# A change to a kernel

A Trainium2 kernel in raw Bass. Each change is traced through the code before it is run; then its result is given, and at the end why.

## The inputs

From the reference program:

~~~python
kernel_name = 'mk_hybrid_d1_jaxref_r8_90fca9'
~~~

The reference program's inputs, by name, type and shape:

~~~text
L0_attn_a_x: float32 [4, 1024, 128]
L0_attn_a_omega_proj_w: float32 [2016, 128]
L0_attn_a_omega_proj_b: float32 [2016]
L0_attn_a_omega_out_w: float32 [128, 64]
L0_attn_a_omega_out_b: float32 [128]
L0_attn_a_vq_proj_in_w: float32 [64, 128]
L0_attn_a_vq_proj_in_b: float32 [64]
L0_attn_a_vq_proj_out_w: float32 [128, 64]
L0_attn_a_vq_proj_out_b: float32 [128]
L0_attn_a_codebook: float32 [32, 64]
L0_attn_a_omega_mix: float32 []
L0_attn_a_vq_mix: float32 []
L0_attn_a_norm_w: float32 [128]
L0_attn_b_Wq: float32 [16, 8, 128]
L0_attn_b_bq: float32 [16, 8]
L0_attn_b_Wk: float32 [16, 8, 128]
L0_attn_b_bk: float32 [16, 8]
L0_attn_b_Wv: float32 [16, 8, 128]
L0_attn_b_bv: float32 [16, 8]
L0_attn_b_Wo: float32 [128, 128]
L0_attn_b_bo: float32 [128]
L0_ffn_router_w: float32 [8, 128]
L0_ffn_w1: float32 [8, 128, 256]
L0_ffn_w2: float32 [8, 256, 128]
~~~

## The kernel

This version passes the check below. Parts that the changes do not touch are left out, as marked.

~~~python
from contextlib import ExitStack
import concourse.bass as bass
from concourse import mybir
ALU = mybir.AluOpType
ACT = mybir.ActivationFunctionType
AX = mybir.AxisListType
F32 = mybir.dt.float32
F32R = mybir.dt.float32r
I32 = mybir.dt.int32
U32 = mybir.dt.uint32
SP, PE = mybir.EngineType.SP, mybir.EngineType.PE
P = 128
B, L, D = 4, 1024, 128
TPB = L // P
BLK = 512
NBLK = B * L // BLK
TPK = BLK // P
LNA = 4
RMS_GROUPS = ((0, 2), (2, 2), (4, 2), (6, 2))
OD = 64
VD, VC = 64, 32
E, HID = 8, 256
CH = HID // P
H, DH = 16, 8
HG = 4
NG = H // HG
# ... lines 27 to 29 left out
LN_EPS, RMS_EPS, NORM_EPS = 1e-5, 1e-6, 1e-12
RSQRT_MAGIC = 1597463007.0
OMEGA_HALF = OD * OD // 2
C_ID, C_NMQ, C_NMK, C_IOTA, C_ONE, C_END = 0, 128, 129, 130, 162, 163
# ... lines 34 to 103 left out
def hybrid_layer(nc, a, out):
    AR, DR = bank_order()
    ctx = ExitStack()
    with ctx:
        def sb(name, shape, dt=F32):
            return ctx.enter_context(nc.sbuf_tensor(name, shape, dt))
# ... lines 110 to 121 left out
        SC = sb("SC", [P, 4096])
        VH = sb("VH", [P, 2048])
        Vg = sb("Vg", [P, 2, TPB, HG, RB])
# ... lines 125 to 131 left out
        woT = sb("woT", [P, D])
# ... lines 133 to 136 left out
        cbb = sb("cbb", [P, D])
        small = sb("small", [P, 64])
        ones = sb("ones", [P, P])
        ones_r = sb("ones_r", [P, P], F32R)
        crow_r = sb("crow_r", [P, B * D], F32R)
        hb = sb("hb", [P, TPK, D])
        hbs = sb("hbs", [P, B, TPB, D])
        tri = sb("tri", [P, P])
        ident = cst[:, C_ID:C_ID + P]
# ... lines 146 to 158 left out
        hbA = w2f.rearrange("p (r t d) -> p r t d", r=LNA, d=D)
        par_buf = (VH[:], w2f)
# ... lines 161 to 176 left out
        xs = [nc.dram_tensor(f"xs{b}", (RT * P, D), F32, kind="Internal").ap() for b in range(B)]
        yd = [nc.dram_tensor(f"yd{b}", (RT * P, D), F32, kind="Internal").ap() for b in range(B)]
        wqf = Vg[:].rearrange("p a t j r -> p (a t j r)")[:, 0:2 * NG * P]
        st = sb("st", [P, LNA * TPK, 6])
        mv = sb("mv", [P, LNA * TPK, 2])
# ... lines 182 to 187 stand in the diff
        hsum = sb("hsum", [P, NBLK])
        hm = sb("hm", [P, B])
        lgT = sb("lgT", [E, BLK])
        lgb = sb("lgb", [P, TPB, E])
# ... lines 192 to 218 left out
        Ub = vgf[0:OD, 1024:1280].rearrange("p (b j) -> p b j", b=B)
        Nn = SC[0:OD, 1024:1280].rearrange("p (b j) -> p b j", b=B)
        Wout = vgf[0:OD, 1280:1408]
        Wouth = vgf[0:OD, 1408:1536]
# ... lines 223 to 225 left out
        code = vgf[0:VC, 1728:1792]
        coden = vgf[0:VC, 1792:1856]
# ... lines 228 to 231 left out
        row = lgT[0:1, :].rearrange("p (k d) -> p k d", k=4)
        cbrow = vgf[0:1, 1920:2048]
# ... lines 234 to 240 left out
        ssn = sb("ssn", [VC, 2])
# ... lines 242 to 250 left out
        bvc = sb("bvc", [P, 1])
        mix = small[:, 0:1]
        vqm = small[:, 1:2]
        six = ps("six", [P, 6, BLK])
        big, s1 = six[:, 0:4], six[:, 4:6]
        sm = six[:, 2:6].rearrange("p (r a) n -> p r (a n)", a=2)
        acc = ps("acc", [P, BLK])
        misc = ps("misc", [P, BLK])
# ... lines 259 to 266 stand in the diff
            "vq_ready", "crow_done", "crow_ready", "mg_ready", "cb_ready", "cbr_done", "cbr_taken", "cbb_done",
            "cbb_ready", "a2_done", "a2_sq", "t_ready", "x1_ready",
            "empty_ready", "emptied0", "emptied1", "emptied2", "emptied3", "tri_ready", "tri_step", "rows_ready", "rows_turned", "rows_stored",
            "lgs_done", "d2_ready", "ed2_ready", "both_ready", "rank_done", "dest_ready", "tw_ready",
# ... lines 271 to 274 left out
            "act_filled", "act_taken", "max_filled", "max_taken", "pv_done", "acc_stored",
            "qkp_done", "qkp_taken", "qk_split", "high_masked", "mx_ready", "pool_step", "mx_merged", "q_shifted", "qs_ready",
            "ot_done", "o_normed", "obt_done", "obt_stored", "wo_done", "x_added", "x_biased",
            "vg_ready", "out_stored", "mx_zeroed")}
# ... lines 279 to 284 stand in the diff
            return sum(LN_BLOCKS[1:kind]) + n + 1
        def sparse_index(f, b):
            return B * f + b
        def beside_index(f, b):
# ... lines 289 to 297 left out
        def ln_beside(kind, n):
            return sum(("ln", k, m) not in AR for k in range(kind + 1) for m in range(LN_BLOCKS[k])
                       if (k, m) <= (kind, n))
        def h_turned(kind, n):
            if ("ln", kind, n) in AR:
                return G_("act_filled"), AR["ln", kind, n] + 1
            return G_("lnt_done"), ln_beside(kind, n)
        def h_copied(kind, n):
            if ("ln", kind, n) in AR:
                return G_("act_taken"), AR["ln", kind, n] + 1
            return G_("ht_ready"), ln_beside(kind, n)
# ... lines 309 to 314 left out
        def bank_a1(n):
            return misc[:] if n % 2 == 0 else acc[:]
        def bank_a2(n):
            return six[:, n, :] if n < 6 else acc[:] if n == 6 else six[:, 3, :]
        line_bank, unit_bank = s1[:, 0, :], big[:, 2, :]
        def result_bank(n):
            return big[:, 3, :] if n % 2 else acc[:]
        def rows_bank(f, b):
            return six[:, 3, :] if f and b < 3 else misc[:]
        def route_bank(f, b):
            return six[:, 0, :] if f == 0 and b == 0 else s1[:, 1, :]
# ... lines 326 to 340 left out
        def _(sp):
            xv = a["x"].rearrange("b (p i) d -> p b (i d)", p=P)
            for b in range(B):
                sp.dma_start(x[:, b * L:(b + 1) * L], xv[:, b, :]).then_inc(x_loaded[b], 16)
                if b == 0:
                    sp.dma_start(cst[:], a["cst"]).then_inc(G_("cst_loaded"), 16)
            sp.dma_start(w_om, a["w_om"]).then_inc(G_("wom_loaded"), 16)
            for dst, src in ((Wout, a["woutT"]), (wpi, a["wpiT"]), (wpo, a["wpoT"]), (code, a["cb"]),
                             (row[0:1, 0, :], a["bpo"]), (row[0:1, 1, :], a["bout"]), (row[0:1, 2, :], a["bo"]),
                             (bpc[:], a["bpi"].rearrange("a n -> n a")), (bpb, a["bpi"].broadcast_to([B, VD])),
                             (mix, a["mix"].broadcast_to([P, 1])), (vqm, a["vqm"].broadcast_to([P, 1])),
                             (nwb[:], a["nw"].broadcast_to([P, D])), (bvc[:], a["bv"].rearrange("a n -> n a"))):
                sp.dma_start(dst, src).then_inc(G_("vq_loaded"), 16)
            for dst, src in ((wqf[:, 0:NG * P], a["wqs"]), (wqf[:, NG * P:2 * NG * P], a["wks"]),
                             (rwf[:], a["rwT"])):
                sp.dma_start(dst, src).then_inc(G_("wqk_loaded"), 16)
# ... lines 357 to 367 stand in the diff
                             ).then_inc(G_(f"emptied{b}"), 16)
            sp.wait_ge(G_("empty_ready"), 1)
            empty_lines(0)
            for hv in range(2):
                sp.wait_ge(G_("par_taken"), 4 * (hv + 1))
                for b in range(B):
                    sp.dma_start(Ub[hv * 32:(hv + 1) * 32, b, :],
                                 par_buf[hv][b:b + 1, :].rearrange("o (i j) -> o i j", j=OD)
                                 ).then_inc(G_("ub_loaded"), 16)
            sp.wait_ge(G_("ub_loaded"), 32 * B)
            sp.dma_start(w1s[:].rearrange("p (e h) -> p e h", e=E),
                         a["w1"].rearrange("e d h -> d e h")).then_inc(G_("w1_loaded"), 16)
            sp.dma_start(w2s[:], a["w2"].rearrange("e (c h) d -> h (e c) d", c=CH)).then_inc(G_("w2_loaded"), 16)
            for b in range(1, B):
                empty_lines(b)
            def load_lines(f, b):
                n = sparse_index(f, b)
                sp.wait_ge(G_(f"sent{b}"), 16 * SEND * (f + 1))
                if n >= 2:
                    sp.wait_ge(G_("lines_turned"), RGROUPS * (n - 1))
                for g in range(RGROUPS):
                    if n:
                        sp.wait_ge(G_(f"line{g}"), 16 * n)
                    if f and b == 0 and g == 0:
                        sp.wait_ge(G_("act_filled"), AR["exp", STEP1 - STEPS - 1, HG - 1] + 1)
                    if f and b == 0 and g == 4:
                        sp.wait_ge(G_("act_filled"), len(AR))
                    t = slice(TG * g, min(RT, TG * (g + 1)))
                    sp.dma_start(lines_in[b][:, t, :], xs[b].rearrange("(r p) d -> p r d", p=P)[:, t, :]
                                 ).then_inc(G_(f"line{g}"), 16)
            def keep_lines(f, b, g):
                n = RGROUPS * sparse_index(f, b) + g
                sp.wait_ge(G_("yg_stored"), n + 1)
                t = slice(TG * g, min(RT, TG * (g + 1)))
                sp.dma_start(yd[b].rearrange("(r p) d -> p r d", p=P)[:, t, :],
# ... lines 403 to 405 left out
            def store(b, u):
                sp.dma_start(ov[:, ds(b, 1), u, :], x[:, ds(b * L + u * BLK, BLK)]
# ... lines 408 to 416 left out
            for b in range(B):
                for u in range(2):
                    sp.wait_ge(G_("mixed"), mixed_count(1, b, u))
                    store(b, u)
            sp.wait_ge(G_("out_stored"), 16 * NBLK)
        @block.gpsimd
        def _(pl):
            pl.memset(ones[:], 1.0).then_inc(G_("fills_done"), 1)
            pl.memset(empty, 0.0).then_inc(G_("empty_ready"), 1)
            pl.wait_ge(G_("fills_done"), 1)
            pl.tensor_copy(ones_r[:], ones[:]).then_inc(G_("fills_done"), 1)
            pl.wait_ge(G_("cst_loaded"), 16)
            pl.wait_ge(G_("wqk_loaded"), 48)
# ... lines 430 to 465 left out
            def residual_add(n):
                pl.wait_ge(G_("t_ready"), n + 1)
                pl.tensor_tensor(x[:, n * BLK:(n + 1) * BLK], x[:, n * BLK:(n + 1) * BLK], tA[:, n % 2, :],
                                 ALU.add).then_inc(G_("x1_ready"), 1)
            def low_part(kind, n):
                pl.wait_ge(*h_copied(kind, n))
                pl.tensor_tensor(hTl[:, ds((n % 4) * BLK, BLK)], hf_block(n), hTh[:, ds((n % 4) * BLK, BLK)]
                                 .bitcast(F32), ALU.subtract).then_inc(G_("hlo_ready"), 1)
            def hf_block(n):
                return VH[:, ds(1024 + (n % 2) * BLK, BLK)]
            def early_rows(f, b):
                pl.wait_ge(G_("scale_ready"), 1)
                for c in range(TPB):
                    ins = pl.tensor_scalar(hbs[:, b, c, :], x[:, b * L + c * D:b * L + (c + 1) * D],
                                           mv[:, c, 0:1], rs[:, c:c + 1], ALU.subtract, ALU.mult)
# ... lines 481 to 483 left out
            for s, (hi, lo) in enumerate(((wqh, wql), (wkh, wkl))):
                pl.tensor_copy(hi[:], wq4[:, s]).then_inc(G_("wqk_split"), 1)
                pl.wait_ge(G_("wqk_split"), 2 * s + 1)
                pl.tensor_tensor(lo[:], wq4[:, s], hi[:].bitcast(F32), ALU.subtract).then_inc(G_("wqk_split"), 1)
# ... lines 488 to 490 left out
            for n in range(6, NBLK):
# ... lines 492 to 498 left out
            fetch_batch(0, 0)
            send(0, 3)
            fetch_start(0, 1)
# ... lines 502 to 508 stand in the diff
            def group_values(g):
                v = Vst.rearrange("p (t h d) -> p t h d", t=TPB, d=DH)[:, :, HG * g:HG * (g + 1), :]
                pl.tensor_tensor(Vg[:, g % 2, :, :, 0:DH], v, one.broadcast_to([P, TPB, HG, DH]), ALU.mult).then_inc(G_("vg_ready"), 1)
            def split_out(G, task):
# ... lines 513 to 518 left out
                pl.tensor_tensor(tr[:, task % 2, :], qf[:, task % 2, :], mask.broadcast_to([P, BLK]), ALU.mult
                                 ).then_inc(G_("high_masked"), 1)
                pl.wait_ge(G_("high_masked"), 4 * G + task + 1)
                pl.tensor_tensor(dst, qf[:, task % 2, :], tr[:, task % 2, :].bitcast(F32), ALU.add
# ... lines 523 to 525 left out
            def mix_results(b, u, k):
                pl.wait_ge(G_(f"back{b}{u}"), 16 * TPB)
                pl.wait_ge(G_("weights_ready"), b - 1)
                half = slice(TPK * u, TPK * (u + 1))
                y = lines_back[b][:, k, half, :]
                xh = x[:, ds(b * L + u * BLK, BLK)].rearrange("p (i d) -> p i d", d=D)
                mixing(pl.tensor_tensor(y, y, pw[:, b, k, half].rearrange("p (i o) -> p i o", o=1)
                                        .broadcast_to([P, TPK, D]), ALU.mult))
                ins = pl.tensor_tensor(xh, xh, y, ALU.add)
# ... lines 535 to 538 left out
            def minus_max(G, half):
# ... lines 540 to 543 left out
                link(pl.tensor_scalar(mh[:, :, :, 24].bitcast(F32R), mxc[:], -1.0, None, ALU.mult))
                link(pl.tensor_tensor(mxr[:], mxc[:], mh[:, :, :, 24], ALU.add))
                pl.tensor_scalar(mh[:, :, :, 25], mxr[:], -1.0, None, ALU.mult).then_inc(G_("mx_ready"), 1)
            def shift_queries(G, half):
                pl.wait_ge(*act_taken("turn", G, half))
                qh = Q[:, G % NG, half * BLK:(half + 1) * BLK]
                pl.tensor_tensor(qh, turned[:], qh.bitcast(F32), ALU.add).then_inc(G_("q_shifted"), 1)
# ... lines 551 to 604 left out
            for G in range(GROUPS):
# ... lines 606 to 640 left out
                if G == 0:
                    for i in range(6, TPB):
                        fetch(0, 3, i)
                    pl.wait_ge(G_("cbb_ready"), 1)
# ... lines 645 to 659 left out
        def _(act):
            def ht_out(kind, n, guard=None):
                act.wait_ge(*h_turned(kind, n))
                if guard is not None:
                    act.wait_ge(*guard)
                ring = ("ln", kind, n) in AR
                bank = act_banks[AR["ln", kind, n] % ACT_BANKS] if ring else misc[:]
# ... lines 667 to 676 stand in the diff
                    act.wait_ge(G_("a2_sq"), n)
                for i in range(TPK):
                    ins = act.activation(sqA[:, i * D:(i + 1) * D], bank_a2(n)[:, i * P:(i + 1) * P], ACT.Square,
                                         accum_out=ssq[:, n * TPK + i:n * TPK + i + 1])
                ins.then_inc(G_("a2_sq"), 1)
            bqs = small[:, 8:8 + NG]
            def proj_out(G, task):
# ... lines 684 to 687 left out
                bias = bqs[:, g:g + 1] if q else bqk[:, NG + g:NG + g + 1]
                if G == 0:
                    act.wait_ge(G_("qkp_done"), task + 1)
                    bank = misc[:]
                else:
                    bank = taken_bank("proj", G, task)
                act.activation(qf[:, q, :], bank, ACT.Identity, bias=bias, scale=DH ** -0.5 if q else 1.0
                               ).then_inc(G_("act_taken" if G else "qkp_taken"), 1)
            def lo_free(kind, n):
                return G_("hlo_ready"), low_count(kind, n) - 2
            def rows_out(f, b, u):
# ... lines 699 to 701 left out
                act.activation(hfs[:, u * BLK:(u + 1) * BLK], rows_bank(f, b), ACT.Copy).then_inc(G_("rows_stored"), 1)
# ... lines 703 to 705 left out
            def lines_out(f, b, g):
# ... lines 707 to 711 left out
                act.activation(hTs[:, n % 2, 0:w], line_bank[:, 0:w], ACT.Copy).then_inc(G_("lines_stored"), 1)
            def result_out(f, b, g):
# ... lines 714 to 718 left out
                act.activation(ys[:, n % 3, 0:w], result_bank(n)[:, 0:w], ACT.Copy).then_inc(G_("yg_stored"), 1)
# ... lines 720 to 743 left out
                        ht_out(2, (s - 33) // 3)
                    elif not f and s in (41, 43, 45, 46):
                        proj_out(0, (41, 43, 45, 46).index(s))
                result_out(f, B - 1, RGROUPS - 1)
# ... lines 748 to 753 stand in the diff
                second_weight(0, 0)
                for u in range(2):
                    rows_out(0, 1, u)
                second_weight(0, 1)
                act.wait_ge(G_("attw_loaded"), 64)
                act.activation(bqs, bqk[:, 0:NG], ACT.Copy, scale=DH ** -0.5).then_inc(G_("qs_ready"), 1)
                act.wait_ge(G_("qs_ready"), 1)
                act.wait_ge(G_("ub_loaded"), 32 * B)
# ... lines 762 to 766 left out
            def attention_end(e):
                if e in (2, 3):
                    act.wait_ge(G_("obt_done"), e - 1)
                    act.activation(oT2[:, (e - 2) * BLK:(e - 1) * BLK], misc[:], ACT.Copy).then_inc(G_("obt_stored"), 1)
# ... lines 771 to 775 left out
            def side_task(s):
# ... lines 777 to 779 left out
                if task[0] == "v":
                    if task[1] >= 2 and task[1] % 2 == 0:
                        act.wait_ge(G_("vg_ready"), 2 * task[1])
                    act.activation(Vst[:, (task[1] % 2) * BLK:(task[1] % 2 + 1) * BLK], taken_bank(*task), ACT.Copy
# ... lines 784 to 786 left out
                elif task[0] == "route":
                    act.activation(hfe[:, task[2] * BLK:(task[2] + 1) * BLK], taken_bank(*task), ACT.Copy
                                   ).then_inc(G_("act_taken"), 1)
                elif task[0] == "turn":
                    if 2 * task[1] + task[2]:
                        act.wait_ge(G_("q_shifted"), 2 * task[1] + task[2])
                    act.activation(turned[:], taken_bank(*task), ACT.Copy).then_inc(G_("act_taken"), 1)
                elif task[0] == "rows":
                    act.activation(oT2[:, task[2] * BLK:(task[2] + 1) * BLK], taken_bank(*task), ACT.Copy
# ... lines 796 to 798 left out
            def acc_out(i):
# ... lines 800 to 802 left out
                act.activation(accS, acc[:], ACT.Copy).then_inc(G_("acc_stored"), 1)
# ... lines 804 to 824 left out
        def _(dve):
            link = Chain(dve, G_("dve_step"))
            def rsqrt_guess(v, y):
                yi = y.bitcast(I32)
                link(dve.tensor_scalar(yi, v.bitcast(I32), 1, None, ALU.arith_shift_right))
                link(dve.tensor_scalar(yi, yi, -1.0, RSQRT_MAGIC, ALU.mult, ALU.add))
            def rsqrt_turn(v, y, t):
                link(dve.tensor_tensor(t, y, y, ALU.mult))
                link(dve.scalar_tensor_tensor(out=t, in0=t, scalar=-0.5, in1=v, op0=ALU.mult, op1=ALU.mult))
                link(dve.scalar_tensor_tensor(out=y, in0=t, scalar=1.5, in1=y, op0=ALU.add, op1=ALU.mult))
            def rsqrt(v, y, t):
# ... lines 836 to 852 stand in the diff
                    ins = dve.tensor_scalar(dst[:, i, :], x[:, ds(n * BLK + i * D, D)], mean[:, c, 0:1],
                                            scale[:, c:c + 1], ALU.subtract, ALU.mult)
                ins.then_inc(G_("h_ready"), 1)
# ... lines 856 to 869 stand in the diff
                return ap.broadcast_to([ap.shape[0], B, D])
# ... lines 871 to 908 stand in the diff
            link(dve.tensor_tensor(v4n[:], v4[:], v4[:], ALU.mult))
            link(dve.reduce_sum(ssn[0:B, 1:2], v4n[:], AX.X))
            rsqrt(ssn[:], rsn[:], ntn[:])
# ... lines 912 to 937 stand in the diff
            link(dve.tensor_tensor(crowf[0:1], s1[0:1, 0, :].rearrange("p (b d) -> p b d", b=B),
                                   over_b(row[0:1, 0:1, :]), ALU.add))
            link(dve.scalar_tensor_tensor(out=crowf[0:1], in0=crowf[0:1], scalar=vqm[0:1, :],
# ... lines 941 to 948 stand in the diff
                              crowr[0:1].bitcast(F32).rearrange("p (b d) -> p b d", b=B), ALU.subtract
                              ).then_inc(G_("crow_ready"), 1)
            for s in range(3):
                dve.wait_ge(G_("om_done"), s + 1)
                z = acc[0:OD, :].rearrange("p (b d) -> p b d", b=B)
                y = Mg[0:OD]
                if s == 0:
                    dve.scalar_tensor_tensor(out=y, in0=z, scalar=1.0 / 6.0, in1=over_b(Wouth.rearrange(
                        "p (o d) -> p o d", o=1)), op0=ALU.mult, op1=ALU.add).then_inc(G_("om_taken"), 1)
                elif s == 1:
                    dve.tensor_tensor(y, z, over_b(Wout.rearrange("p (o d) -> p o d", o=1)), ALU.add
                                      ).then_inc(G_("om_taken"), 1)
                else:
                    link(dve.tensor_tensor(y, z, over_b(Wout.rearrange("p (o d) -> p o d", o=1)), ALU.add))
            dve.scalar_tensor_tensor(out=Mg[0:OD], in0=Mg[0:OD], scalar=mix[0:OD, :], in1=over_b(idb[0:OD]),
                                     op0=ALU.mult, op1=ALU.add).then_inc(G_("mg_ready"), 1)
            def rms_norm(n, blocks):
                tiles = blocks * TPK
                dve.wait_ge(G_("a2_sq"), n + blocks)
                link(dve.tensor_scalar(ve[:, 0:tiles], ssq[:, n * TPK:n * TPK + tiles], 1.0 / D, RMS_EPS,
                                       ALU.mult, ALU.add))
                ln_rsqrt(tiles)
                for k in range(blocks):
                    if n + k >= 2:
                        dve.wait_ge(G_("x1_ready"), n + k - 1)
                    for i in range(TPK):
                        c = k * TPK + i
                        ins = dve.scalar_tensor_tensor(out=tA[:, k % 2, i * D:(i + 1) * D],
                                                       in0=bank_a2(n + k)[:, i * D:(i + 1) * D],
                                                       scalar=rs[:, c:c + 1], in1=nwb[:], op0=ALU.mult, op1=ALU.mult)
                    ins.then_inc(G_("t_ready"), 1)
            def rows_stats(b, u):
                for i in range(TPK):
                    c = TPK * u + i
                    ins = dve.bn_stats(st[:, c, :], x[:, b * L + c * D:b * L + (c + 1) * D])
                return ins
            def rows_spread(mean=mv[:, 0:TPB]):
                link(dve.memset(pad[:], 0.0))
                for c in range(TPB):
                    ins = dve.bn_aggr(mean[:, c, :], st[:, c, :])
                link(ins)
                link(dve.tensor_scalar(ve[:, 0:TPB], mean[:, :, 1], LN_EPS, None, ALU.add))
            def rows_scale():
                rows_spread()
                ln_rsqrt(TPB)
# ... lines 994 to 1010 left out
            def largest_two():
# ... lines 1012 to 1014 left out
                dve.tensor_tensor(d2[:], m8b[:, :, 1], m8b[:, :, 0], ALU.subtract).then_inc(G_("d2_ready"), 1)
# ... lines 1016 to 1160 left out
            def norm_pieces(b, i):
                if i == 0:
                    dve.wait_ge(G_("mixed"), mixed_count(0, b, 1))
                tiles = slice(TPB * b, TPB * (b + 1))
# ... lines 1165 to 1178 left out
            def attention_end(e):
                if e == 0:
                    dve.wait_ge(G_("ot_done"), 1)
                    normalise(8 * B - 1, misc[:]).then_inc(G_("o_normed"), 1)
                elif e in (3, 4):
                    dve.wait_ge(G_("wo_done"), e - 2)
                    add_output(B - 1, e - 3, misc[:]).then_inc(G_("x_added"), 1)
# ... lines 1186 to 1188 left out
            def maxima(s, i):
                t, th = divmod((s + AHEAD) % STEPS, 2)
                dst = mxp[:, th, t, 0:HG:HG - 1] if i else mxp[:, th, t, 1:HG - 1]
                dve.reduce_max(dst, taken_slot("max", s, i).rearrange("p (a n) -> p a n", a=2),
                               AX.X).then_inc(G_("max_taken"), 1)
# ... lines 1194 to 1229 left out
            def early_step(b, g, kk):
                if g == 1 and kk in (1, 4, 8, 9, 11, 15):
# ... lines 1232 to 1234 left out
                    scale_piece(b, k, mv[:, 0:TPB], rs[:, 0:TPB])
# ... lines 1236 to 1246 left out
                elif g == 3 and kk == 9:
                    dve.wait_ge(*max_taken("rank", b))
                    link(dve.tensor_scalar(tilesi[:], rankS[:, TPB * E:], float(P - 1), None, ALU.add))
                    link(dve.tensor_scalar(tilesi[:], tilesi[:], 7, None, ALU.arith_shift_right))
                    dve.tensor_copy(tilesf[:], tilesi[:]).then_inc(G_("tiles_ready"), 1)
            for s in range(STEP0, STEP1):
# ... lines 1253 to 1262 left out
                if 0 <= G < GROUPS - NG and g < 2 and kk == 6:
                    ln_norm(2, 2 * b + 2 + g)
                if (G, kk) in late_stats:
                    late, k = late_stats[G, kk]
                    dve.wait_ge(G_("pool_mixed"), 2 * late - 2)
                    tiles = slice(TPB * late, TPB * (late + 1))
                    scale_piece(late, k, mv2[:, tiles], rs2[:, tiles])
# ... lines 1270 to 1273 left out
            experts(1)
            for b in range(2, B):
                for u in range(2):
                    add_results(1, b, u)
# ... lines 1278 to 1284 stand in the diff
            pe.wait_ge(G_("cst_loaded"), 16)
# ... lines 1286 to 1303 stand in the diff
            pe.wait_ge(G_("wom_loaded"), 16)
            def omega_params(c):
                if c >= 4:
                    pe.wait_ge(G_("par_taken"), c - 3)
                pe.matmul(big[0:B, c % 4, :], hm[:], w_om[:, c * BLK:(c + 1) * BLK], start=True, stop=True
                          ).then_inc(G_("par_done"), 1)
            for c in range(4):
                omega_params(c)
            pe.wait_ge(G_("cn_ready"), 1)
            pe.transpose(s1[0:VD, 1, 0:VC], coden, ident[0:VC, 0:VC])
            pe.transpose(s1[0:VD, 1, VC:VC + B], v4n[:], ident[0:B, 0:B]).then_inc(G_("cnt_done"), 1)
            omega_params(4)
            omega_params(5)
            pe.wait_ge(G_("cnt_taken"), 1)
            pe.matmul(s1[0:B, 1, 64:64 + VC], vnT[:], cnT[:], start=True, stop=True).then_inc(G_("vsc_done"), 1)
            omega_params(6)
            omega_params(7)
            pe.wait_ge(G_("oh_ready"), 1)
            pe.transpose(s1[0:VC, 1, 128:128 + B], oh[:], ident[0:B, 0:B]).then_inc(G_("oht_done"), 1)
            pe.wait_ge(G_("oht_taken"), 1)
            pe.matmul(s1[0:VD, 1, 160:160 + B], code, ohT[:], start=True, stop=True).then_inc(G_("code_done"), 1)
            pe.wait_ge(G_("vq_ready"), 1)
            for b in range(B):
                ins = pe.matmul(s1[0:1, 0, b * D:(b + 1) * D], vqT[:, b:b + 1], wpo, start=True, stop=True)
            ins.then_inc(G_("crow_done"), 1)
            pe.wait_ge(G_("ub_loaded"), 32 * B)
            pe.wait_ge(G_("ht_ready"), NBLK)
            for b in range(B):
                ins = pe.transpose(misc[0:OD, b * OD:(b + 1) * OD], Ub[:, b, :], ident[0:OD, 0:OD])
            ins.then_inc(G_("ubt_done"), 1)
            def second_offset(n):
                pe.matmul(bank_a2(n).rearrange("p (t d) -> p t d", d=D), ones_r[:],
                          crowr[:, ds(n // 2 * D, D)].rearrange("p (o d) -> p o d", o=1).broadcast_to([P, TPK, D]),
                          start=True, stop=False, skip_group_check=True)
            pe.wait_ge(G_("fills_done"), 2)
            pe.wait_ge(G_("nn_ready"), 1)
            for s in range(3):
                if s:
                    pe.wait_ge(G_("om_taken"), s)
                for b in range(B):
                    ins = pe.matmul(acc[0:OD, b * D:(b + 1) * D], Nn[:, b, :], Wout if s == 0 else Mg[0:OD, b, :],
# ... lines 1345 to 1440 left out
            def lines_result(f, b, q):
# ... lines 1442 to 1448 left out
                for r in range(2 * q, min(RT, 2 * q + 2)):
                    for c in range(CH):
                        at = (r % 2 * CH + c) * P
# ... lines 1452 to 1455 left out
            def experts(f):
# ... lines 1457 to 1459 left out
                for s in range(PAIRS * B):
# ... lines 1461 to 1479 left out
                    if not f and s in (33, 36):
                        if s == 36:
                            pe.wait_ge(*h_copied(2, 0))
                        ln_transpose(2, (s - 33) // 3, misc[:]).then_inc(G_("lnt_done"), 1)
                    elif not f and s in (41, 43, 45, 46):
# ... lines 1485 to 1488 left out
                        if task % 2 == 0:
                            pe.wait_ge(G_("hlo_ready"), low_count(2, task // 2))
                        if task:
                            pe.wait_ge(G_("qkp_taken"), task)
                        project(0, task, misc[:]).then_inc(G_("qkp_done"), 1)
                units_turned(f, B - 1, PAIRS - 1)
                for q in (PAIRS - 2, PAIRS - 1):
                    lines_result(f, B - 1, q)
# ... lines 1497 to 1502 stand in the diff
                batch_router(0, 0)
                second_rows(NBLK - 1)
                batch_rank(0, 0)
# ... lines 1506 to 1522 left out
            def attention_end(e):
                if e == 0:
                    pe.wait_ge(G_("acc_stored"), 8 * B)
                    turn_output(misc[:]).then_inc(G_("ot_done"), 1)
                elif e == 1:
                    pe.wait_ge(G_("o_normed"), 1)
                    output_transpose(0, misc[:]).then_inc(G_("obt_done"), 1)
                elif e == 2:
                    pe.wait_ge(G_("obt_stored"), 1)
                    output_transpose(1, misc[:]).then_inc(G_("obt_done"), 1)
                elif e == 3:
                    pe.wait_ge(G_("obt_stored"), 2)
                    output_times_wo(0, misc[:]).then_inc(G_("wo_done"), 1)
                elif e == 4:
                    pe.wait_ge(G_("x_added"), 1)
                    output_times_wo(1, misc[:]).then_inc(G_("wo_done"), 1)
# ... lines 1539 to 1612 left out
            def fill_for_act(s):
# ... lines 1614 to 1621 left out
                elif task[0] == "proj":
                    if task[2] in (0, 2) and task[1] % NG == 0:
                        pe.wait_ge(G_("hlo_ready"), low_count(2, 2 * (task[1] // NG) + task[2] // 2))
# ... lines 1625 to 1740 left out
~~~

## The check

Each version is built for the chip and then run in the instruction-level simulator with its race detector on. The run must end, and the outputs must be finite and agree with the reference within bounds. A version can fail by a data race, a semaphore race, a deadlock, NaN or inf, wrong values, a read of memory that it has not written, or a refusal by the build. The simulator fills memory that was never written with NaN and refuses most reads of bytes that still belong to an earlier tile.

## Change 1, to the kernel above

~~~diff
--- before.py
+++ after.py
@@ -182,6 +182,9 @@
         ve = sb("ve", [P, LNA * TPK])
         rs = sb("rs", [P, LNA * TPK])
         mv2 = sb("mv2", [P, NBLK * TPK, 2])
+        nms = sb("nms", [P, NBLK * TPK])
+        om_bias = sb("om_bias", [OD, OD])
+        om_skew = sb("om_skew", [OD, OD])
         rs2 = sb("rs2", [P, NBLK * TPK])
         nt = sb("nt", [P, LNA * TPK])
         ssq = sb("ssq", [P, NBLK * TPK])
@@ -259,8 +262,8 @@
         act_banks = (six[:, 0, :], six[:, 1, :], misc[:])
         S = {n: sem(n) for n in (
             "x0_loaded", "x1_loaded", "x2_loaded", "x3_loaded", "cst_loaded", "w1_loaded", "w2_loaded",
-            "wom_loaded", "vq_loaded", "attw_loaded", "wqk_loaded", "ub_loaded", "bu0_loaded", "bu1_loaded",
-            "dve_step", "h_ready", "lnt_done", "ht_ready", "hlo_ready",
+            "wom_loaded", "vq_loaded", "attw_loaded", "wqk_loaded", "ub_loaded",
+            "dve_step", "h_ready", "shift_ready", "h_scaled", "bias_loaded", "bias_turned",  "lnt_done", "ht_ready", "hlo_ready",
             "wqk_split", "pool_zeroed", "fills_done",
             "hm_ready", "vqp_done", "par_done", "par_taken", "ubt_done", "nn_ready", "om_done", "om_taken",
             "cn_ready", "cnt_done", "cnt_taken", "vsc_done", "oh_ready", "oht_done", "oht_taken", "code_done",
@@ -279,6 +282,8 @@
         G_ = S.__getitem__
         x_loaded = [G_(f"x{b}_loaded") for b in range(B)]
         block = ctx.enter_context(nc.Block())
+        def norm_count(n):
+            return NBLK // 2 + n + 1
         def ln_count(kind, n):
             return sum(LN_BLOCKS[:kind]) + n + 1
         def low_count(kind, n):
@@ -357,11 +362,7 @@
             for dst, src in ((wvT[:], a["wvT"]), (woT[:], a["woT"]), (bqk[:, 0:NG], a["bqs"]),
                              (bqk[:, NG:2 * NG], a["bks"])):
                 sp.dma_start(dst, src).then_inc(G_("attw_loaded"), 16)
-            for hv in range(2):
-                if hv:
-                    sp.wait_ge(G_("lnt_done"), NBLK)
-                sp.dma_start(par_buf[hv][32:32 + B, :], a["b_om"][:, hv * OMEGA_HALF:(hv + 1) * OMEGA_HALF]
-                             .broadcast_to([B, OMEGA_HALF])).then_inc(G_(f"bu{hv}_loaded"), 16)
+            sp.dma_start(om_bias[:], a["b_om"].rearrange("o (i j) -> (o i) j", j=OD)).then_inc(G_("bias_loaded"), 16)
             def empty_lines(b):
                 sp.dma_start(xs[b].rearrange("(r p) d -> p r d", p=P),
                              empty.rearrange("p (o d) -> p o d", o=1).broadcast_to([P, RT, D])
@@ -502,7 +503,7 @@
             for i in range(TPK):
                 fetch(0, 1, i)
             def bias_block(n):
-                pl.wait_ge(G_("h_ready"), ln_count(2, n))
+                pl.wait_ge(G_("h_ready"), norm_count(n))
                 xb = x[:, ds(n * BLK, BLK)].rearrange("p (t c) -> p t c", c=D)
                 pl.tensor_tensor(xb, xb, cbb[:].rearrange("p (o c) -> p o c", o=1).broadcast_to([P, TPK, D]),
                                  ALU.add).then_inc(G_("x_biased"), 1)
@@ -667,10 +668,30 @@
                 act.activation(VH[:, ds(1024 + (n % 2) * BLK, BLK)], bank, ACT.Copy)
                 act.activation(hTh[:, ds((n % 4) * BLK, BLK)], bank, ACT.Copy
                                ).then_inc(G_("act_taken" if ring else "ht_ready"), 1)
-            for n in range(NBLK):
+            def first_norm(n):
+                act.wait_ge(G_("shift_ready"), n // LNA + 1)
+                if n >= LNA:
+                    act.wait_ge(G_("lnt_done"), n - LNA + 1)
+                scale = rs if n >= LNA else rs2
+                for i in range(TPK):
+                    c = n * TPK + i
+                    at = n % LNA * TPK + i
+                    ins = act.activation(hbA[:, n % LNA, i, :], x[:, c * D:(c + 1) * D], ACT.Identity,
+                                         bias=nms[:, c:c + 1], scale=scale[:, at:at + 1])
+                ins.then_inc(G_("h_scaled"), 1)
+            def first_turned(n):
                 act.wait_ge(G_("lnt_done"), ln_count(0, n))
                 act.activation(hTa[:, n * BLK:(n + 1) * BLK], bank_a1(n), ACT.Copy,
                                accum_out=hsum[:, n:n + 1]).then_inc(G_("ht_ready"), 1)
+            for n in range(0, NBLK, LNA):
+                first_norm(n + 1)
+                first_norm(n + 3)
+                for k in range(LNA):
+                    first_turned(n + k)
+            for c in range(8):
+                act.wait_ge(G_("par_done"), c + 1)
+                act.activation(par_buf[c // 4][0:B, (c % 4) * BLK:(c % 4 + 1) * BLK], big[0:B, c % 4, :], ACT.Copy
+                               ).then_inc(G_("par_taken"), 1)
             def square_sums(n):
                 act.wait_ge(G_("a2_done"), n + 1)
                 if n:
@@ -748,6 +769,10 @@
             def experts_begin():
                 for n in range(NBLK - 1):
                     square_sums(n)
+                act.wait_ge(G_("cbr_done"), 1)
+                act.activation(cbrow, misc[0:1, 256:256 + D], ACT.Copy).then_inc(G_("cbr_taken"), 1)
+                act.wait_ge(G_("cbb_done"), 1)
+                act.activation(cbb[:], misc[:, 0:D], ACT.Copy).then_inc(G_("cbb_ready"), 1)
                 for u in range(2):
                     rows_out(0, 0, u)
                 square_sums(NBLK - 1)
@@ -836,17 +861,17 @@
                 rsqrt_guess(v, y)
                 for _ in range(3):
                     rsqrt_turn(v, y, t)
-            def ln_stats(n, tiles=TPK):
+            def ln_stats(n, tiles, mean):
                 for i in range(tiles):
                     ins = dve.bn_stats(st[:, i, :], x[:, ds(n * BLK + i * D, D)])
                 link(ins)
                 dve.memset(pad[:], 0.0)
                 for i in range(tiles):
-                    ins = dve.bn_aggr(mv[:, i, :], st[:, i, :])
+                    ins = dve.bn_aggr(mean[:, i, :], st[:, i, :])
                 link(ins)
-                link(dve.tensor_scalar(ve[:, 0:tiles], mv[:, 0:tiles, 1], LN_EPS, None, ALU.add))
-            def ln_rsqrt(tiles=TPK):
-                rsqrt(ve[:, 0:tiles], rs[:, 0:tiles], nt[:, 0:tiles])
+                link(dve.tensor_scalar(ve[:, 0:tiles], mean[:, 0:tiles, 1], LN_EPS, None, ALU.add))
+            def ln_rsqrt(tiles=TPK, scale=rs):
+                rsqrt(ve[:, 0:tiles], scale[:, 0:tiles], nt[:, 0:tiles])
             def ln_apply(n, dst, k, mean=mv, scale=rs):
                 for i in range(TPK):
                     c = k * TPK + i
@@ -856,14 +881,7 @@
             def ln_norm(kind, n):
                 if n:
                     dve.wait_ge(*h_turned(kind, n - 1))
-                if kind == 2:
-                    ln_apply(n, hb, n, mv2, rs2)
-                else:
-                    ln_apply(n, hb, 0)
-            def layer_norm(kind, n):
-                ln_stats(n)
-                ln_rsqrt()
-                ln_norm(kind, n)
+                ln_apply(n, hb, n, mv2, rs2)
             def n_is(n, v):
                 return isinstance(n, int) and n == v
             def over_b(ap):
@@ -871,38 +889,33 @@
             for n in range(0, NBLK, LNA):
                 for b in range(n // 2, (n + LNA) // 2):
                     dve.wait_ge(x_loaded[b], 16)
-                ln_stats(n, LNA * TPK)
-                ln_rsqrt(LNA * TPK)
-                if n == LNA:
-                    dve.wait_ge(G_("vq_loaded"), 13 * 16)
-                    link(dve.tensor_tensor(coden, code, code, ALU.mult))
-                    link(dve.memset(ssn[:], 1.0))
-                    link(dve.reduce_sum(ssn[:, 0:1], coden, AX.X))
-                    link(dve.tensor_scalar(row[0:1, 3, :], row[0:1, 1, :], mix[0:1, :], None, ALU.mult))
-                    link(dve.tensor_scalar(Wouth, Wout, 0.5, None, ALU.mult))
-                    dve.wait_ge(G_("cbr_done"), 1)
-                    dve.tensor_tensor(cbrow, s1[0:1, 1, 256:256 + D], row[0:1, 2, :], ALU.add
-                                      ).then_inc(G_("cbr_taken"), 1)
-                for k in range(LNA):
+                mean, scale = (mv, rs) if n else (mv2, rs2)
+                ln_stats(n, LNA * TPK, mean)
+                ln_rsqrt(LNA * TPK, scale)
+                tiles = slice(n * TPK, (n + LNA) * TPK)
+                dve.scalar_tensor_tensor(out=nms[:, tiles], in0=mean[:, 0:LNA * TPK, 0], scalar=-1.0,
+                                         in1=scale[:, 0:LNA * TPK], op0=ALU.mult, op1=ALU.mult
+                                         ).then_inc(G_("shift_ready"), 1)
+                for k in range(0, LNA, 2):
                     if n:
                         dve.wait_ge(G_("lnt_done"), n + k - LNA + 1)
-                    ln_apply(n + k, hbA[:, k], k)
+                    ln_apply(n + k, hbA[:, k], k, mean, scale)
+            dve.wait_ge(G_("vq_loaded"), 13 * 16)
+            link(dve.tensor_tensor(coden, code, code, ALU.mult))
+            link(dve.memset(ssn[:], 1.0))
+            link(dve.reduce_sum(ssn[:, 0:1], coden, AX.X))
+            link(dve.tensor_scalar(row[0:1, 3, :], row[0:1, 1, :], mix[0:1, :], None, ALU.mult))
+            link(dve.tensor_scalar(Wouth, Wout, 0.5, None, ALU.mult))
+            dve.wait_ge(G_("bias_turned"), 1)
+            link(dve.tensor_tensor(om_skew[:], s1[0:OD, 1, 0:OD], om_bias[:], ALU.subtract))
             dve.memset(both[:, TPB * E:(TPB + 1) * E], 0.0)
             dve.tensor_tensor(upto[:], iota[:, 0:E].rearrange("p (e o) -> p e o", o=1).broadcast_to([P, E, E]),
                               iota[:, 0:E].rearrange("p (o e) -> p o e", o=1).broadcast_to([P, E, E]), ALU.is_ge)
-            dve.wait_ge(G_("cbb_done"), 1)
-            dve.tensor_copy(cbb[:], s1[:, 0, 0:D]).then_inc(G_("cbb_ready"), 1)
             dve.wait_ge(G_("ht_ready"), NBLK)
             dve.wait_ge(G_("cst_loaded"), 16)
             hs2 = hsum[:].rearrange("p (b u) -> p b u", u=2)
             link(dve.tensor_tensor(hm[:], hs2[:, :, 0], hs2[:, :, 1], ALU.add))
             dve.tensor_scalar(hm[:], hm[:], 1.0 / L, None, ALU.mult).then_inc(G_("hm_ready"), 1)
-            def omega_params(c):
-                dve.wait_ge(G_(f"bu{c // 4}_loaded"), 16)
-                dve.wait_ge(G_("par_done"), c + 1)
-                buf, cols = par_buf[c // 4], slice((c % 4) * BLK, (c % 4 + 1) * BLK)
-                dve.tensor_tensor(buf[0:B, cols], big[0:B, c % 4, :], buf[32:32 + B, cols], ALU.add
-                                  ).then_inc(G_("par_taken"), 1)
             dve.wait_ge(G_("vqp_done"), 1)
             link(dve.tensor_tensor(v4[:], s1[0:B, 0, 64:128], bpb, ALU.add))
             link(dve.tensor_scalar(vT[:], s1[0:VD, 0, 0:B], bpc[:, 0:1], None, ALU.add))
@@ -912,26 +925,21 @@
             link(dve.tensor_scalar(rsn[:], rsn[:], 1.0 / NORM_EPS, None, ALU.min))
             dve.tensor_scalar(coden, code, rsn[:, 0:1], None, ALU.mult)
             dve.tensor_scalar(v4n[:], v4[:], rsn[0:B, 1:2], None, ALU.mult).then_inc(G_("cn_ready"), 1)
-            for c in range(4):
-                omega_params(c)
             dve.wait_ge(G_("cnt_done"), 1)
             dve.tensor_copy(cnT[:], s1[0:VD, 1, 0:VC])
             dve.tensor_copy(vnT[:], s1[0:VD, 1, VC:VC + B]).then_inc(G_("cnt_taken"), 1)
-            omega_params(4)
-            omega_params(5)
             dve.wait_ge(G_("vsc_done"), 1)
             link(dve.tensor_copy(sc4[:], s1[0:B, 1, 64:64 + VC]))
             link(dve.max(m84[:], sc4[:]))
             link(dve.max_index(ix4[:], m84[:], sc4[:]))
             link(dve.tensor_copy(if4[:], ix4[:, 0:1]))
             dve.tensor_scalar(oh[:], iota[0:B, :], if4[:, 0:1], None, ALU.is_equal).then_inc(G_("oh_ready"), 1)
-            omega_params(6)
-            omega_params(7)
             dve.wait_ge(G_("oht_done"), 1)
             dve.tensor_copy(ohT[:], s1[0:VC, 1, 128:128 + B]).then_inc(G_("oht_taken"), 1)
             dve.wait_ge(G_("code_done"), 1)
             link(dve.tensor_tensor(vqT[:], s1[0:VD, 1, 160:160 + B], vT[:], ALU.subtract))
             dve.tensor_tensor(vqT[:], vqT[:], vT[:], ALU.add).then_inc(G_("vq_ready"), 1)
+            dve.wait_ge(G_("par_done"), 8)
             link(dve.memset(crowf, 0.0))
             link(dve.tensor_copy(crowr.rearrange("p (b d) -> p b d", b=B), crowf))
             dve.wait_ge(G_("crow_done"), 1)
@@ -941,8 +949,11 @@
                                           in1=over_b(row[0:1, 3:4, :]), op0=ALU.mult, op1=ALU.add))
             idb = ident.rearrange("p (o d) -> p o d", o=1)
             dve.tensor_copy(Mg[OD:P], over_b(idb[OD:P]))
+            dve.wait_ge(G_("ub_loaded"), 32 * B)
+            link(dve.tensor_tensor(Nn[:], Ub, om_skew[:].rearrange("p (o j) -> p o j", o=1).broadcast_to([OD, B, OD]),
+                                   ALU.subtract))
             dve.wait_ge(G_("ubt_done"), 1)
-            dve.tensor_tensor(Nn[:], misc[0:OD, 0:B * OD].rearrange("p (b j) -> p b j", b=B), Ub,
+            dve.tensor_tensor(Nn[:], misc[0:OD, 0:B * OD].rearrange("p (b j) -> p b j", b=B), Nn[:],
                               ALU.subtract).then_inc(G_("nn_ready"), 1)
             link(dve.tensor_copy(crowr[0:1].rearrange("p (b d) -> p b d", b=B), crowf[0:1]))
             dve.tensor_tensor(crowr[32:33].rearrange("p (b d) -> p b d", b=B), crowf[0:1],
@@ -1278,7 +1289,7 @@
         @block.tensor
         def _(pe):
             def ln_transpose(kind, n, bank):
-                pe.wait_ge(G_("h_ready"), ln_count(kind, n))
+                pe.wait_ge(G_("h_ready"), norm_count(n))
                 for i in range(TPK):
                     ins = pe.transpose(bank[:, i * P:(i + 1) * P], hb[:, i, :], ident)
                 return ins
@@ -1286,18 +1297,16 @@
             for n in range(NBLK):
                 if n >= 2:
                     pe.wait_ge(G_("ht_ready"), n - 1)
-                pe.wait_ge(G_("h_ready"), n + 1)
+                if n % 2:
+                    pe.wait_ge(G_("h_scaled"), n // 2 + 1)
+                else:
+                    pe.wait_ge(G_("h_ready"), n // 2 + 1)
                 for i in range(TPK):
                     ins = pe.transpose(bank_a1(n)[:, i * P:(i + 1) * P], hbA[:, n % LNA, i, :], ident)
                 ins.then_inc(G_("lnt_done"), 1)
                 if n == LNA - 1:
-                    pe.wait_ge(G_("attw_loaded"), 64)
-                    pe.wait_ge(G_("vq_loaded"), 13 * 16)
-                    pe.matmul(s1[0:1, 1, 256:256 + D], bvc[:], woT[:], start=True, stop=True
-                              ).then_inc(G_("cbr_done"), 1)
-                    pe.wait_ge(G_("cbr_taken"), 1)
-                    pe.wait_ge(G_("fills_done"), 1)
-                    pe.matmul(s1[:, 0, 0:D], ones[0:1, :], cbrow, start=True, stop=True).then_inc(G_("cbb_done"), 1)
+                    pe.wait_ge(G_("bias_loaded"), 16)
+                    pe.transpose(s1[0:OD, 1, 0:OD], om_bias[:], ident[0:OD, 0:OD]).then_inc(G_("bias_turned"), 1)
             pe.wait_ge(G_("hm_ready"), 1)
             pe.matmul(s1[0:VD, 0, 0:B], wpi, hm[:], start=True, stop=True)
             pe.matmul(s1[0:B, 0, 64:128], hm[:], wpi, start=True, stop=True).then_inc(G_("vqp_done"), 1)
@@ -1497,6 +1506,14 @@
             def experts_begin():
                 for n in range(NBLK - 1):
                     second_rows(n)
+                pe.wait_ge(G_("attw_loaded"), 64)
+                pe.wait_ge(G_("vq_loaded"), 13 * 16)
+                pe.matmul(misc[0:1, 256:256 + D], bvc[:], woT[:], start=True, stop=False)
+                pe.matmul(misc[0:1, 256:256 + D], ones[0:1, 0:1], row[0:1, 2, :], start=False, stop=True
+                          ).then_inc(G_("cbr_done"), 1)
+                pe.wait_ge(G_("cbr_taken"), 1)
+                pe.matmul(misc[:, 0:D], ones[0:1, :], cbrow, start=True, stop=True).then_inc(G_("cbb_done"), 1)
+                pe.wait_ge(G_("cbb_ready"), 1)
                 for u in range(2):
                     turn_rows(0, 0, u)
                 pe.wait_ge(G_("wqk_loaded"), 48)
~~~

### Trace

1. Hunks in order.
- Buffers `nms` [P,32], `om_bias` and `om_skew` [64,64] are added.
- Semaphores `bu0_loaded`/`bu1_loaded` go. `shift_ready`, `h_scaled`, `bias_loaded` and `bias_turned` arrive.
- `norm_count(n)` = 4+n+1.
- SP loads `b_om` once as 64x64, not into rows 32..35 of `par_buf`.
- `bias_block` and `ln_transpose` wait on `norm_count`.
- ScalarE normalises odd blocks into `hbA` and evacuates `big` into `par_buf`.
- `experts_begin` on ScalarE and TensorE gains the `cbrow`/`cbb` work, in `misc`.
- VectorE keeps the even blocks and writes `nms`, `om_skew` and a two-step `Nn`. It loses `omega_params` and `cbb`.
- TensorE transposes `om_bias` into `s1[0:OD, 1, 0:OD]`.

2. Statistics. With NBLK=8, LNA=4 and TPK=4, group 0 uses `mv2`/`rs2` columns 0..15, and group 1 uses `mv`/`rs` columns 0..15. `nms` is (mean * -1.0) * scale, in columns 0..15 and then 16..31. ScalarE computes x*scale + nms with `at = n % LNA * TPK + i`. Block 1 reads `rs2[4..7]` and `nms[4..7]`. Block 7 reads `rs[12..15]` and `nms[28..31]`. The algebra gives (x-mean)*rs. The last `rsqrt_turn` is linked before `nms` reads its result, and the bn_aggr group ends in a link too. Bias and scale as [P,1] operands are legal on ScalarE.

3. Can group 1 spoil what ScalarE still reads from group 0? Group 1 writes `rs`, `mv` and `nms[16..31]`, while blocks 1 and 3 read `rs2` and `nms[0..15]`. The sets are disjoint. `rs` is next written in `rms_norm`, after VectorE's `dve.wait_ge(G_("ht_ready"), NBLK)`, and ScalarE's `first_norm(7)` precedes the eighth `ht_ready`.

4. `hbA` slots.
- Even blocks: VectorE emits `h_ready` 1..4 for blocks 0,2,4,6. TensorE waits `n // 2 + 1` = 1,2,3,4.
- Odd blocks: `h_scaled` 1..4 for blocks 1,3,5,7, with matching waits.
- Reuse: block 4 waits `lnt_done` 1, block 6 waits 3, block 5 waits 2 and block 7 waits 4. Each value means the slot's previous block has been transposed.

5. Is there a cycle? ScalarE issues norm 1, norm 3, then turned 0..3. TensorE at block 2 waits `ht_ready` 1, which turned(0) supplies after `lnt_done` 1. ScalarE norms 5 and 7 wait `lnt_done` 2 and 4, already reached. After block 3, TensorE waits `bias_loaded`; that DMA follows SP issues with no wait in front. VectorE waits `bias_turned` only after its own blocks 4 and 6 are issued, which need `lnt_done` 1 and 3. There is no cycle.

6. Later `h_ready` values: the first phase ends at 4, and `ln_norm(2, n)` takes it to 5+n, which is `norm_count(n)`. `layer_norm` and the one-argument form of `ln_stats` are gone. No printed line calls them; hidden callers cannot be judged.

7. Omega parameters. ScalarE copies `big[0:B, c % 4]` after `par_done` c+1, and TensorE for c>=4 waits `par_taken` c-3. `par_buf[1]` is `w2f`, the storage of `hbA`. ScalarE writes it only after `first_turned(7)`, whose wait is `lnt_done` 8, so every transpose has read it. SP waits `par_taken` 4 and then 8, with all increments from ScalarE.

8. VectorE formerly learned through its own parameter work that the `w_om` reads were finished. The new `dve.wait_ge(G_("par_done"), 8)` stands before the `crowf`, `crowr`, `Mg` and `Nn` writes, so an alias with `w_om` is covered. The buffers written before it (`cnT`, `vnT`, `oh`, `vqT`) keep their relation to `par_done` 8 partly open: the old stream had waited 6 before `sc4`. Their allocations are left out.

9. Bias algebra: skew = b^T - b. First `Nn` = u - b^T + b, then u^T - `Nn` = u^T - u + b^T - b, which is (u+b)^T - (u+b). The first operation is linked before the second. `Ub` is covered by `ub_loaded` 128, and the DMAs are 2*4*16 = 128. The inputs share start partition 0, and only one input of the second operation is PSUM.

10. `s1[0:OD, 1, 0:OD]`: VectorE reads it under a link after `bias_turned`. TensorE next writes that bank after `cn_ready`, later in VectorE's stream. The transpose's operands are fp32, with `cst_loaded` waited for at the top.

11. Removed TensorE waits: `vq_loaded` 208 guarded `wpi`, `wpo`, `code` and `Wout`. TensorE's first such read follows `hm_ready`, and VectorE waited for `vq_loaded` 13*16 before raising it. `fills_done` 1 is replaced by the later `fills_done` 2, before `experts_begin`. `attw_loaded` 64 is repeated before `woT`.

12. The moved `cbb` chain. The last user of `misc` before it is the `Ub` transpose, read by VectorE before `nn_ready`, on which TensorE waits. `bank_a2` for n=0..6 is `six` banks 0..5 and `acc`, never `misc`. Two matmuls (start, then stop) sum bv*wo and bo in columns 256..383. ScalarE copies to `cbrow`, TensorE waits `cbr_taken` and writes `misc[:, 0:D]`, ScalarE copies to `cbb`, and TensorE waits `cbb_ready` before `turn_rows` reuses `misc`. No two engines touch the bank at once.

13. Cycle in that chain? ScalarE reaches it after `square_sums(0..6)`, needing `a2_done` 7, and TensorE has issued `second_rows(0..6)` by then. `square_sums(7)` comes later on both sides, after the row turns. It closes.

14. Lifetimes: `row` is in `lgT`, and its entry 2 is now read in `experts_begin`, before `batch_router(0, 0)` makes the first logits. `cbrow` is `vgf[0:1, 1920:2048]`, now written and read much later than before. Does GpSimd or VectorE fill `Vg` around then? The printed `Vg` writer, `group_values`, belongs to attention, and the printed `pl.wait_ge(G_("cbb_ready"), 1)` is in G == 0. The constant fill of `Vg`, and whatever orders it, is in left-out lines. This place is open, and it would be a race if nothing orders the fill against the write and read of `cbrow`.

15. Space grows by 128+256+256 = 640 bytes per partition; the total cannot be formed.

16. Weighing: every printed handshake balances, and the values agree up to rounding. The riskiest new access is ScalarE's write of `hbA` slots, closed by `act.wait_ge(G_("lnt_done"), n - LNA + 1)`. The late life of `cbrow` in `vgf` remains the main doubt, with no printed line showing a conflict. The forecast is a pass, with a data race as the likeliest alternative.

Verdict before the run: it passes the check (chance of passing: 69 in 100).

### Result

The version passed the check.

## Why change 1 passed

A near version failed with a data race:

~~~text
RaceCondition: Single-core race (core 0)
READ(Vg) without proper synchronization with prior op WRITE(Vg) which is DVE instruction #152, but this READ is only synchronized with DVE instructions through #146.
Prior Instruction I-5581 : DVE TensorTensor wait:S[ub_loaded]>=128 out=[dt.float32@Vg_set+1024:[[2048, 64], [1, 256]]] in=[dt.float32@Vg_set+1024:[[2048, 64], [1, 256]], dt.float32@om_skew_set:[[64, 64], [0, 4], [1, 64]]] op=AluOpType.subtract  update:S[dve_step]++1
[cut]
~~~

From that version to this one:

~~~diff
--- before.py
+++ after.py
@@ -951,8 +951,8 @@
             dve.tensor_copy(Mg[OD:P], over_b(idb[OD:P]))
             dve.wait_ge(G_("ub_loaded"), 32 * B)
-            link(dve.tensor_tensor(Ub, Ub, om_skew[:].rearrange("p (o j) -> p o j", o=1).broadcast_to([OD, B, OD]),
+            link(dve.tensor_tensor(Nn[:], Ub, om_skew[:].rearrange("p (o j) -> p o j", o=1).broadcast_to([OD, B, OD]),
                                    ALU.subtract))
             dve.wait_ge(G_("ubt_done"), 1)
-            dve.tensor_tensor(Nn[:], misc[0:OD, 0:B * OD].rearrange("p (b j) -> p b j", b=B), Ub,
+            dve.tensor_tensor(Nn[:], misc[0:OD, 0:B * OD].rearrange("p (b j) -> p b j", b=B), Nn[:],
                               ALU.subtract).then_inc(G_("nn_ready"), 1)
             link(dve.tensor_copy(crowr[0:1].rearrange("p (b d) -> p b d", b=B), crowf[0:1]))
~~~

The delicate place is the raw `Ub`. TensorE transposes it into `misc` after `pe.wait_ge(G_("ub_loaded"), 32 * B)` and `pe.wait_ge(G_("ht_ready"), NBLK)`. Neither wait covers the new VectorE subtraction, which starts on the same `ub_loaded` value. The passing version writes that result elsewhere: `link(dve.tensor_tensor(Nn[:], Ub, om_skew[:]...`. Both engines then only read `Ub`. `Nn` lies in `SC`, the link orders its first write before the second operation, and TensorE reads it only after `nn_ready`.

The near version wrote the difference back into `Ub`. The message names that DVE subtract #152, with output and input both at `Vg_set+1024` over 64 partitions and 256 elements, which is `Ub`. The READ was synchronized only through DVE #146. The reader is cut from the message; it is likely the TensorE transpose of `Ub`. The order also matters for the value: u^T - (u - skew) needs u^T from the unmodified `Ub`, so an early write would change the formula as well (not run).

The deciding rule comes from the message and the code: a write needs an ordering with another engine's read of the same bytes. The Trainium skill's overview page agrees that engines are parallel and synchronize only through semaphores.

On a chip. No chip run of this version is shown, and a pass in the simulator leaves that open.

The trace in hindsight. The forecast was right. Steps 9 and 12 carry the pass at this place. Step 9 gets the algebra, the link and `ub_loaded` 128 right, and step 12 has `nn_ready` guard the reuse of `misc`. Neither states that TensorE's transpose reads `Ub` with no ordering against the VectorE subtraction, so the choice of `Nn` as output goes unexamined. Step 16 ranks the `hbA` writes as riskiest instead.

The recounted values 128, 640, `lnt_done` 1, 3, 2, 4 and `norm_count` 5+n hold.

The result settles, for the simulator, the doubts left on unseen lines: `cbrow` in `vgf` (step 14), the aliases written before `par_done` 8 (step 8), hidden callers (step 6) and the space total (step 15).

To carry over. When an added operation on one engine transforms a buffer that another engine reads after the same load semaphore, check whether it writes in place. Such a write needs its own ordering against that read, while a separate output leaves two harmless reads.
